# A change to a kernel

A Trainium2 kernel in raw Bass. Each change is traced through the code before it is run; then its result is given, and at the end why.

## The inputs

The reference program's inputs, by name, type and shape:

~~~text
x: float32 [32, 128, 128]
ctx_1024: float32 [32, 128, 128]
L0_xattn_Wq: float32 [128, 128]
L0_xattn_bq: float32 [128]
L0_xattn_Wk: float32 [128, 128]
L0_xattn_bk: float32 [128]
L0_xattn_Wv: float32 [128, 128]
L0_xattn_bv: float32 [128]
L0_xattn_Wo: float32 [128, 128]
L0_xattn_bo: float32 [128]
L0_ffn_Win: float32 [128, 64]
L0_ffn_bin_: float32 [64]
L0_ffn_W1: float32 [64, 16]
L0_ffn_b1: float32 [64, 16]
L0_ffn_W2: float32 [64, 16]
L0_ffn_b2: float32 [64]
L0_ffn_Wout: float32 [64, 128]
L0_ffn_bout: float32 [128]
L1_xattn_ln_gamma: float32 [128]
L1_xattn_ln_beta: float32 [128]
L1_xattn_w_q: float32 [128, 1024]
L1_xattn_w_kv: float32 [128, 2048]
L1_xattn_w_out: float32 [1024, 128]
L1_xattn_b_out: float32 [128]
L1_xattn_gate: float32 [1]
L1_ffn_Wg: float32 [128, 8]
L1_ffn_bg: float32 [8]
L1_ffn_W1: float32 [8, 128, 512]
L1_ffn_b1: float32 [8, 512]
L1_ffn_W2: float32 [8, 512, 128]
L1_ffn_b2: float32 [8, 128]
~~~

## The kernel

This version passes the check below. Parts that the changes do not touch are left out, as marked.

~~~python
from contextlib import ExitStack
import concourse.bass as bass
from concourse import mybir
F32 = mybir.dt.float32
F32R = mybir.dt.float32r
F16 = mybir.dt.float16
I32 = mybir.dt.int32
U32 = mybir.dt.uint32
ALU = mybir.AluOpType
ACT = mybir.ActivationFunctionType
AX_X = mybir.AxisListType.X
P = 128
B = 32
J = 4
G = B // J
N = J * P
TOPK = 32
BLANK = -3.0e38
M, INNER = 64, 16
HT = M * INNER // P
HEADS, DH = 16, 64
QUADS = HEADS // 4 * J
E, HID = 8, 512
HC = HID // P
LN_EPS = 1e-5
GATE_EPS = 1e-12
LEAD = 2
# ... lines 28 to 32 left out
        self.eng, self.sem, self.gone_by = eng, sem, gone_by
        self.base, self.n, self.i, self.per, self.first = 0, 0, 0, 0, 0
    def loop(self, i, first, per):
        self.base += self.n
        self.i, self.first, self.per, self.n = i, first, per, 0
# ... lines 38 to 41 left out
    def did(self, ins):
        ins.then_inc(self.sem, 1)
        self.n += 1
    def after(self):
        self.eng.wait_ge(self.sem, self.i * self.per + (self.base - self.first * self.per + self.n))
# ... lines 47 to 49 left out
def build(nc, t, out):
    with ExitStack() as ctx:
        def sb(name, shape, dt=F32):
            return ctx.enter_context(nc.sbuf_tensor(name, shape, dt))
        def sem(name):
            return ctx.enter_context(nc.semaphore(name))
        x_all = sb("x_all", [P, G, N])
# ... lines 57 to 61 left out
        x32 = sb("x32", [P, N])
        xhi = sb("xhi", [P, N], F32R)
        xlo = sb("xlo", [P, N], F32R)
# ... lines 65 to 68 left out
        hid = sb("hid", [P, 8, N])
        w0raw = sb("w0raw", [P, 4, P])
        w0T = sb("w0T", [P, 3, P])
        wvo = sb("wvo", [P, P])
        ctxA = hid[:, 0, :]
        qA = hid[:, 1, :]
        kA = hid[:, 2, :]
        vA = hid[:, 3, :]
# ... lines 77 to 84 left out
        boA = sb("boA", [P, P])
        boB = sb("boB", [P, P])
        boC = sb("boC", [P, P])
        bo_in = sb("bo_in", [P, 3, P])
        vrows = sb("vrows", [8, P])
        w1row = sb("w1row", [HT, P])
        b1row = sb("b1row", [HT, P])
        binrow = sb("binrow", [HT, P])
        w2row = sb("w2row", [HT, P])
        crow = sb("crow", [HT, P])
        moe_b1row = sb("moe_b1row", [E * HC, P])
        cols = sb("cols", [P, 64])
        VC, CC, W2C, B1C = 0, 8, 16, 24
        bcol = sb("bcol", [P, 2, P])
        win = sb("win", [P, M])
        w2o = sb("w2o", [P, HT, P])
        wout0 = sb("wout0", [M, P])
        wzhi = sb("wzhi", [P, HT * P], F32R)
        wzlo = sb("wzlo", [P, HT * P], F32R)
        gate = sb("gate", [P, 1])
        tgate = sb("tgate", [P, 1])
        mhi = sb("mhi", [P, HEADS * P], F32R)
        mlo = sb("mlo", [P, HEADS * P], F32R)
        vohi = sb("vohi", [P, HEADS * P], F32R)
        volo = sb("volo", [P, HEADS * P], F32R)
# ... lines 110 to 124 left out
        hhi, hlo = h16[:, 0, :, :], h16[:, 1, :, :]
        wg = sb("wg", [P, E])
        bg = sb("bg", [P, E])
        b2e = sb("b2e", [E, P])
# ... lines 129 to 143 left out
        zb = vp[:, :, :].rearrange("p j n -> p (j n)").rearrange("p (k n) -> p k n", n=N)
# ... lines 145 to 147 left out
        wq_raw = vflat[:, 0:1024]
        wkv_raw = vflat[:, 1024:3072]
        wo_raw = vflat[:, 3072:4096].rearrange("p (a n) -> p a n", n=P)
        qflat = qp[:, :, :].rearrange("p h n -> p (h n)")
        wT = [qflat[:, 1024 * k:1024 * (k + 1)].rearrange("p (a n) -> p a n", n=P) for k in range(3)]
        w1b = qflat[:, 3072:4096]
        wz32 = w2hi[:, :, :].rearrange("p a n -> p (a n)").bitcast(F32)[:, 0:1024]
        woutrep = w2lo[:, :, :].rearrange("p a n -> p (a n)").bitcast(F32)[:, 0:1024].rearrange("p (k n) -> p k n", n=P)
# ... lines 156 to 167 stand in the diff
        pool_own2 = sem("pool_own2")
        dve_own = sem("dve_own")
        act_own = sem("act_own")
        gone_by = sem("gone_by")
        set_pe = sem("set_pe")
        set_act = sem("set_act")
        set_dve = sem("set_dve")
        xn_ok = sem("xn_ok")
        xn_turned = sem("xn_turned")
        x32_ok = sem("x32_ok")
        xsplit_ok = sem("xsplit_ok")
        ctx_turned = sem("ctx_turned")
        ctxA_ok = sem("ctxA_ok")
        x_done = [sem(f"x_done{p}") for p in range(3)]
        a_q, a_k, a_v, a_s, a_t, a_o = map(sem, ("a_q", "a_k", "a_v", "a_s", "a_t", "a_o"))
        a_qe, a_ke, a_ve, a_se, a_te = map(sem, ("a_qe", "a_ke", "a_ve", "a_se", "a_te"))
# ... lines 184 to 186 left out
        b_z, b_r, b_o = map(sem, ("b_z", "b_r", "b_o"))
# ... lines 188 to 192 left out
        d_hi = sem("d_hi")
        d_h = sem("d_h")
        d_l1, d_g, d_l2, d_comb, d_store = map(sem, ("d_l1", "d_g", "d_l2", "d_comb", "d_store"))
        SIGNALS = {
            "pe": (xn_turned, ctx_turned, a_q, a_k, a_v, a_s, a_t, a_o, b_z, b_o, c_fed, c_s, c_t, c_pv,
                   d_lg, d_gt, d_b2, d_l1, d_l2),
            "act": (x32_ok, ctxA_ok, a_qe, a_ke, a_ve, a_se, a_te, a_exp, b_r, c_qe, c_exp, c_te, d_ex, d_g, d_gte,
                    d_hi),
            "dve": (xn_ok, xsplit_ok, a_first, a_p, c_ve, c_max, c_norm, c_csplit, d_lgs, d_gate,
                    d_init, d_comb, d_h, *x_done),
            "pool": (c_c32, e_split, ctx_kept, xb_ok),
        }
# ... lines 205 to 211 stand in the diff
            return a[:, P * j:P * (j + 1)]
        def bank(b):
            return ps[:, b, :]
# ... lines 215 to 221 left out
                FEEDS += [("q", s, 0), ("q", s, 1)]
            FEEDS += [("v", s, 0)]
# ... lines 224 to 232 stand in the diff
        def _(sp):
# ... lines 234 to 242 stand in the diff
                sp.dma_start(ctx_raw[:, :].rearrange("p (j d) -> p j d", j=J),
                             c_v[:, bass.ds(i, 1), :, :].rearrange("t a j d -> t (a j) d")).then_inc(ld_ctx, 16)
            def load_expert(e):
                sp.wait_ge(e_split, LEAD + e)
                sp.sem_inc(gone_by, 1)
                sp.dma_start(w1_raw[:, :].unsqueeze(1),
                             t["L1_ffn_W1"].rearrange("e p h -> p e h")[:, bass.ds(e, 1), :]).then_inc(ld_e, 16)
                sp.dma_start(w2_raw[:, :, :],
                             t["L1_ffn_W2"].rearrange("e (c p) n -> p e c n", p=P)[:, bass.ds(e, 1), :, :]
# ... lines 252 to 301 stand in the diff
            with sp.Fori(0, G) as i:
                sp.wait_ge(d_comb, LEAD + E * i + E)
                sp.sem_inc(gone_by, 1)
# ... lines 305 to 312 stand in the diff
            pool.memset(ident[:, :], 0.0).then_inc(pool_own, 1)
            pool.iota(iota_i[:, :], pattern=[[1, E]], base=0, channel_multiplier=0).then_inc(pool_own, 1)
            pool.wait_ge(pool_own, 2)
# ... lines 316 to 321 stand in the diff
                pool.tensor_tensor(x, x, bias[:, :].unsqueeze(1).to_broadcast([P, J, P]), ALU.add).then_inc(xb_ok, 1)
            def keep_ctx(i):
                pool.wait_ge(ctxA_ok, LEAD + i + 1)
                pool.tensor_copy(grp(ctxT_all, i), ctxA).then_inc(ctx_kept, 1)
            def split_expert(e):
# ... lines 327 to 333 left out
                pool.tensor_scalar(raw2, raw2, float(W2SCALE), None, ALU.mult).then_inc(pool_own, 1)
                pool.wait_ge(pool_own, 3 * e + 4)
                pool.tensor_copy(w2, raw2).then_inc(pool_own, 1)
                pool.tensor_tensor(l, raw, w.bitcast(F32), ALU.subtract).then_inc(pool_own2, 1)
                pool.wait_ge(pool_own, 3 * e + 5)
                pool.tensor_tensor(l2, raw2, w2, ALU.subtract).then_inc(e_split, 1)
            def a_step(g):
# ... lines 341 to 349 stand in the diff
                a_step(i + 1)
                split_expert(i)
            add_bias(G - 1, 2 * G, boB)
# ... lines 353 to 358 left out
            with pool.Fori(0, G - 1) as i:
                add_bias(i, C_NORM + 1 + i, boC)
                for j in range(J):
                    pool.wait_ge(c_s, LEAD + QUADS * i + 4 * j + 4)
                    pool.tensor_copy(blk(c32, j), blk(grp(ctxT_all, i + 1), j)).then_inc(c_c32, 1)
            add_bias(G - 1, C_NORM + G, boC)
        @block.tensor
        def _(pe):
            start(pe, "pe")
            def turn(dst, src, n=P, mark=None):
                ins = pe.transpose(dst, src, ident[0:n, 0:n])
                if mark is not None:
                    ins.then_inc(mark, 1)
            def split_mm(dst, wh, wl, ah, al, mark=None):
                pe.matmul(dst, wh, ah, start=True, stop=False)
                pe.matmul(dst, wh, al, start=False, stop=False)
                ins = pe.matmul(dst, wl, ah, start=False, stop=True)
                if mark is not None:
                    ins.then_inc(mark, 1)
            def turn_x(n, *free):
                pe.wait_ge(xn_ok, LEAD + n + 1)
                pe.wait_ge(x32_ok, LEAD + n)
                for s, v in free:
                    pe.wait_ge(s, LEAD + v)
                for j in range(J):
                    turn(blk(bank(TURN), j), blk(xn, j), mark=xn_turned if j == J - 1 else None)
            def turn_ctx(i, x_count):
                pe.wait_ge(ld_ctx, 16 * i + 16)
# ... lines 387 to 440 stand in the diff
                    pe.wait_ge(x_done[B_PH], LEAD + i)
                for j in js:
                    for k in range(HT):
                        ins = pe.matmul(blk(bank(2), j), blk(zb[:, k, :], j), w2o[:, k, :],
# ... lines 445 to 483 stand in the diff
                    left, right = (wT[0], wT[1]) if s < 4 else (wT[2], wo_raw)
# ... lines 485 to 496 stand in the diff
                def feed_bank(f):
                    if f < 2:
# ... lines 499 to 507 left out
                def feed_q(f):
# ... lines 509 to 511 left out
                    for k in range(2):
                        h = 4 * (s % 4) + 2 * a + k
                        w = slice(P * h, P * (h + 1))
                        split_mm(b[:, N // 2 * k:N // 2 * (k + 1)], mhi[:, w], mlo[:, w], xhi[:, c], xlo[:, c],
                                 mark=c_fed if k else None)
# ... lines 517 to 571 left out
            def logits(n):
                pe.wait_ge(x32_ok, LEAD + D_NORM + n + 1)
# ... lines 574 to 576 left out
            def d_step(i, first=False, last=False):
                def layer1(e):
                    for c in range(HC):
                        if e == 0:
                            pe.wait_ge(d_g, LEAD + E * HC * i)
                        else:
                            pe.wait_ge(d_g, LEAD + E * HC * i + HC * (e - 1) + c + 1)
                        w = slice(HID * e + P * c, HID * e + P * (c + 1))
                        split_mm(bank(c), w1hi[:, w], w1lo[:, w], xhi[:, :], xlo[:, :], mark=d_l1)
                def layer2(e):
                    pe.wait_ge(d_h, LEAD + E * i + e + 1)
                    pe.wait_ge(d_comb, LEAD + E * i + e - 1)
                    for j in range(J):
                        for c in range(HC):
# ... lines 591 to 594 left out
                            ins = pe.matmul(dst, blk(hlo[:, k, :], j), w2hi[:, w, :], start=False, stop=(c == HC - 1))
                    ins.then_inc(d_l2, 1)
                pe.wait_ge(xsplit_ok, LEAD + 2 * G + i + 1)
                for s in range(E + 1):
                    if s < E:
# ... lines 600 to 606 stand in the diff
                        ins.then_inc(d_gt, 1)
                    if s == 4 and not last:
# ... lines 609 to 615 stand in the diff
                        ins.then_inc(d_b2, 1)
                    if s == 5 and not last:
# ... lines 618 to 629 left out
        def _(act):
            start(act, "act")
            def empty_turn(n, aff, *freed):
                act.wait_ge(xn_turned, LEAD + n + 1)
                for s, v in freed:
                    act.wait_ge(s, LEAD + v)
                if aff:
                    act.activation(x32[:, :], bank(TURN), ACT.Identity, scale=cols[:, VC + 2:VC + 3],
                                   bias=cols[:, VC + 3:VC + 4]).then_inc(x32_ok, 1)
                else:
                    act.activation(x32[:, :], bank(TURN), ACT.Copy).then_inc(x32_ok, 1)
            def empty_ctx(g):
                act.wait_ge(ctx_turned, LEAD + g + 1)
                act.wait_ge(a_v, LEAD + g)
# ... lines 644 to 669 stand in the diff
                act.wait_ge(a_t, LEAD + g)
                for j in range(J):
                    ins = act.activation(blk(eA, j), blk(sA, j), ACT.Exp, bias=negA[:, j:j + 1])
                ins.then_inc(a_exp, 1)
            def a_turned(g):
                act.wait_ge(a_t, LEAD + g + 1)
                act.wait_ge(a_o, LEAD + g)
                act.activation(ptA, bank(6), ACT.Copy).then_inc(a_te, 1)
            def b_hidden(i, ks):
# ... lines 679 to 717 stand in the diff
            b_hidden(G - 1, range(HT))
            empty_turn(C_NORM, True, (b_z, HT * G), (xsplit_ok, G))
            def c_step(i, first=False, last=False, tail=False):
                for s in range(QUADS, QUADS + 3) if tail else range(QUADS):
                    for f, (kind, fs, a) in enumerate(FEEDS):
                        if fs == s and kind == "q":
                            h = 4 * (s % 4) + 2 * a
                            act.wait_ge(c_fed, LEAD + NF * i + f + 1)
                            act.activation(qp[:, h:h + 2, :].rearrange("p h n -> p (h n)"), bank(4 + f % 2),
                                           ACT.Copy).then_inc(c_qe, 1)
                    u = s - 1
                    if u < QUADS and (u >= 0 or not first):
# ... lines 730 to 732 left out
                        for a in range(4):
                            ins = act.activation(blk(pr[:, u % 4, :], a), blk(bank(u % 2), a), ACT.Exp, scale=-1.0,
                                                 bias=nmax[:, u % 4, a:a + 1], accum_out=psums[:, u % 4, a:a + 1])
                        ins.then_inc(c_exp, 1)
                    u = s - 3
                    if u < QUADS and (u >= 0 or not first):
# ... lines 739 to 741 left out
                        act.activation(pt[:, u % 2, :], bank(2 + u % 2), ACT.Copy).then_inc(c_te, 1)
# ... lines 743 to 752 left out
            def d_step(i, last):
                for e in range(E):
                    act.wait_ge(d_h, LEAD + E * i + e - 1)
                    for c in range(HC):
# ... lines 757 to 770 stand in the diff
                        gate_exp(i + 1)
# ... lines 772 to 774 left out
        def _(dve):
# ... lines 776 to 811 left out
            MOMENTS, RSTD, SCALE = 2 * J + 1, 11, J - 1
            NORM = MOMENTS + RSTD + SCALE
            def norm(src, n):
                moments(src)
                rstd()
                scale(src, n)
            def split_x(n):
                dve.wait_ge(x32_ok, LEAD + n + 1)
# ... lines 820 to 861 stand in the diff
                for r in range(TOPK // 8):
                    src = sA if r == 0 else work
                    for j in range(J):
                        own.did(dve.max(top8[:, r, j, :], blk(src, j)))
# ... lines 866 to 885 left out
            def a_update(g, xb_count):
                dve.wait_ge(a_o, LEAD + g + 1)
                dve.wait_ge(xb_ok, LEAD + xb_count)
                own.after()
                for j in range(J):
                    xj = blk(grp(x_all, g), j)
                    dve.scalar_tensor_tensor(xj, blk(bank(6), j), rA[:, j:j + 1], xj, ALU.mult,
                                             ALU.add).then_inc(x_done[A_PH], 1)
            def b_update(i, xb_count):
                dve.wait_ge(b_o, LEAD + i + 1)
                dve.wait_ge(xb_ok, LEAD + xb_count)
                x = grp(x_all, i)
                dve.tensor_tensor(x, x, bank(2), ALU.add).then_inc(x_done[B_PH], 1)
            def ab_step(i, more=True):
# ... lines 900 to 919 stand in the diff
            own.end_loop(G - 2)
            ab_step(G - 2, False)
            def split_ctx(src, j):
                own.did(dve.tensor_copy(blk(chi, j), src))
                own.after()
                dve.tensor_tensor(blk(clo, j), src, blk(chi, j).bitcast(F32), ALU.subtract).then_inc(c_csplit, 1)
# ... lines 926 to 936 left out
            def c_step(i, first=False, last=False, tail=False):
                nxt = None if tail else x_all[:, 0, :] if last else grp(x_all, i + 1)
                for s in range(QUADS, QUADS + 5) if tail else range(QUADS):
                    if s % 4 == 0 and (s >= 8 or not first):
# ... lines 941 to 945 left out
                        dve.tensor_tensor(xj, xj, bank(6)[:, 0:P], ALU.add).then_inc(x_done[C_PH], 1)
# ... lines 947 to 986 left out
            with dve.Fori(1, G - 1) as i:
                own.loop(i, 1, QUADS + 2 * NORM + 1 + 1 + J)
                c_step(i)
            own.end_loop(G - 2)
            c_step(G - 1, last=True)
# ... lines 992 to 999 stand in the diff
                dve.wait_ge(d_store, 16 * LEAD + 16 * i)
                dve.tensor_tensor(acc[:, :], grp(x_all, i), bank(6), ALU.add).then_inc(d_init, 1)
# ... lines 1002 to 1004 left out
            def gate_logits(n):
# ... lines 1006 to 1011 left out
                dve.tensor_tensor(lg[:, :, :], lg[:, :, :], bcast(lmax[:, :]), ALU.subtract).then_inc(d_lgs, 1)
# ... lines 1013 to 1048 left out
            def d_step(i, last):
                dve.wait_ge(d_gate, LEAD + i + 1)
                for s in range(1, E + 3):
# ... lines 1052 to 1058 left out
                    if s >= 3:
                        e = s - 3
                        dve.wait_ge(d_l2, LEAD + E * i + e + 1)
                        for j in range(J):
                            ins = dve.scalar_tensor_tensor(blk(acc, j), blk(bank(4 + e % 2), j), gw[:, j, e:e + 1],
# ... lines 1064 to 1079 left out
            gate_logits(0)
            gates(0)
# ... lines 1082 to 1088 stand in the diff
_INS = ['x', 'ctx_1024', 'L0_xattn_Wq', 'L0_xattn_bq', 'L0_xattn_Wk', 'L0_xattn_bk', 'L0_xattn_Wv', 'L0_xattn_bv',
        'L0_xattn_Wo', 'L0_xattn_bo', 'L0_ffn_Win', 'L0_ffn_bin_', 'L0_ffn_W1', 'L0_ffn_b1', 'L0_ffn_W2',
        'L0_ffn_b2', 'L0_ffn_Wout', 'L0_ffn_bout', 'L1_xattn_ln_gamma', 'L1_xattn_ln_beta', 'L1_xattn_w_q',
        'L1_xattn_w_kv', 'L1_xattn_w_out', 'L1_xattn_b_out', 'L1_xattn_gate', 'L1_ffn_Wg', 'L1_ffn_bg',
# ... lines 1093 to 1107 left out
~~~

## The check

Each version is built for the chip and then run in the instruction-level simulator with its race detector on. The run must end, and the outputs must be finite and agree with the reference within bounds. A version can fail by a data race, a semaphore race, a deadlock, NaN or inf, wrong values, a read of memory that it has not written, or a refusal by the build. The simulator fills memory that was never written with NaN and refuses most reads of bytes that still belong to an earlier tile.

## Change 1, to the kernel above

~~~diff
--- before.py
+++ after.py
@@ -156,12 +156,14 @@
         ps = ctx.enter_context(nc.psum_tensor("ps", [P, 8, N], F32))
         ld_w0 = sem("ld_w0")
         ld_rows = sem("ld_rows")
+        ld_small = sem("ld_small")
         ld_w = sem("ld_w")
+        ld_wo = sem("ld_wo")
         ld_e = sem("ld_e")
         e_split = sem("e_split")
         ctx_kept = sem("ctx_kept")
         xb_ok = sem("xb_ok")
-        ld_x = sem("ld_x")
+        ld_x = [sem(f"ld_x{k}") for k in range(3)]
         ld_ctx = sem("ld_ctx")
         ident_ok = sem("ident_ok")
         pool_own = sem("pool_own")
@@ -205,7 +207,7 @@
         def start(eng, who):
             for s in SIGNALS[who]:
                 eng.sem_inc(s, LEAD)
-        NW0, NROWS, NLW = 4, 23, 3
+        NW0, NROWS, NSMALL, NLW, NWO = 4, 14, 10, 3, P // INNER
         def grp(a, i):
             return a[:, bass.ds(i, 1), :].rearrange("p a n -> p (a n)")
         def blk(a, j):
@@ -224,9 +226,10 @@
         NF = len(FEEDS)
         def q_before(f):
             return sum(kind == "q" for kind, _, _ in FEEDS[:f])
-        SETUP_BANKS = (0, 1, 6)
+        SETUP_BANKS = (0, 1, 2)
         def four_heads(w, s):
             return w[:, :].rearrange("p (g a o n) -> p g a o n", g=2, a=4, o=2)[:, s % 4 // 2, :, s % 2, :]
+        Z_BANKS = (0, 1, 4)
         TURN = 7
         block = ctx.enter_context(nc.Block())
         @block.sync
@@ -234,9 +237,7 @@
             sp.sem_inc(d_store, 16 * LEAD)
             x_v = t["x"].rearrange("(g j) t d -> t g j d", j=J)
             c_v = t["ctx_1024"].rearrange("(g j) t d -> t g j d", j=J)
-            def load(i):
-                sp.dma_start(grp(x_all, i).rearrange("p (j d) -> p j d", j=J),
-                             x_v[:, bass.ds(i, 1), :, :].rearrange("t a j d -> t (a j) d")).then_inc(ld_x, 16)
+            def load_ctx(i):
                 if not isinstance(i, int):
                     sp.wait_ge(ctx_turned, LEAD + i)
                     sp.sem_inc(gone_by, 1)
@@ -252,50 +253,38 @@
                              .rearrange("p a c n -> p (a c) n")).then_inc(ld_e, 16)
                 sp.wait_ge(ld_e, 32 * e + 32)
                 sp.sem_inc(gone_by, 1)
-            load(0)
+            sp.dma_start(x_all[:, 0, :].rearrange("p (j d) -> p j d", j=J), x_v[:, 0, :, :]).then_inc(ld_x[0], 16)
             for k, name in enumerate(("L0_xattn_Wq", "L0_xattn_Wk", "L0_xattn_Wv", "L0_xattn_Wo")):
                 sp.dma_start(w0raw[:, k, :], t[name]).then_inc(ld_w0, 16)
+            load_ctx(0)
             def row(a):
                 return a.rearrange("(a n) -> a n", a=1)
-            n = 0
             for r, name in enumerate(("L0_xattn_bq", "L0_xattn_bk", "L1_xattn_ln_gamma", "L1_xattn_ln_beta",
                                       "L0_xattn_bv")):
                 sp.dma_start(vrows[r:r + 1, :], row(t[name])).then_inc(ld_rows, 16)
-                n += 1
             sp.dma_start(vrows[5:6, 0:M], row(t["L0_ffn_b2"])).then_inc(ld_rows, 16)
             sp.dma_start(vrows[5:6, M:P], row(t["L0_ffn_b2"])).then_inc(ld_rows, 16)
             for r in (6, 7):
                 sp.dma_start(vrows[r:r + 1, :], row(t["L0_xattn_bq"])).then_inc(ld_rows, 16)
-            n += 4
             flat = "(k q) h -> k (q h)"
             sp.dma_start(w1row[:, :], t["L0_ffn_W1"].rearrange(flat, k=HT)).then_inc(ld_rows, 16)
             sp.dma_start(b1row[:, :], t["L0_ffn_b1"].rearrange(flat, k=HT)).then_inc(ld_rows, 16)
             sp.dma_start(w2row[:, :], t["L0_ffn_W2"].rearrange(flat, k=HT)).then_inc(ld_rows, 16)
             sp.dma_start(binrow[:, 0:M // HT], t["L0_ffn_bin_"].rearrange("(k q) -> k q", k=HT)).then_inc(ld_rows, 16)
             sp.dma_start(moe_b1row[:, :], t["L1_ffn_b1"].rearrange("e (c p) -> (e c) p", p=P)).then_inc(ld_rows, 16)
-            for r, name in enumerate(("L0_xattn_bo", "L0_ffn_bout", "L1_xattn_b_out")):
-                sp.dma_start(bo_in[:, r, :], row(t[name]).to_broadcast([P, P])).then_inc(ld_rows, 16)
-            sp.dma_start(gate[:, :], row(t["L1_xattn_gate"]).to_broadcast([P, 1])).then_inc(ld_rows, 16)
-            sp.dma_start(bg[:, :], row(t["L1_ffn_bg"]).to_broadcast([P, E])).then_inc(ld_rows, 16)
-            sp.dma_start(wg[:, :], t["L1_ffn_Wg"]).then_inc(ld_rows, 16)
-            sp.dma_start(b2e[:, :], t["L1_ffn_b2"]).then_inc(ld_rows, 16)
-            sp.dma_start(win[:, :], t["L0_ffn_Win"]).then_inc(ld_rows, 16)
-            sp.dma_start(wout0[:, :], t["L0_ffn_Wout"]).then_inc(ld_rows, 16)
-            sp.dma_start(w1b, row(t["L0_ffn_W1"].rearrange("m h -> (m h)")).to_broadcast([P, M * INNER])).then_inc(ld_rows, 16)
-            n += 15
-            assert n + 0 == NROWS + 1, n
+            sp.dma_start(wq_raw, t["L1_xattn_w_q"]).then_inc(ld_w, 16)
+            sp.dma_start(wkv_raw, t["L1_xattn_w_kv"]).then_inc(ld_w, 16)
+            sp.dma_start(wo_raw, t["L1_xattn_w_out"].rearrange("(a p) n -> p a n", p=P)).then_inc(ld_w, 16)
+            sp.dma_start(x_all[:, 1, :].rearrange("p (j d) -> p j d", j=J), x_v[:, 1, :, :]).then_inc(ld_x[1], 16)
             wo4 = t["L0_ffn_Wout"].rearrange("(k q) n -> q k n", k=HT)
             for q in range(P // INNER):
                 sp.dma_start(woutrep[INNER * q:INNER * (q + 1), :, :],
-                             wo4[q:q + 1, :, :].to_broadcast([INNER, HT, P])).then_inc(ld_w, 16)
-            sp.dma_start(wq_raw, t["L1_xattn_w_q"]).then_inc(ld_w, 16)
-            sp.dma_start(wkv_raw, t["L1_xattn_w_kv"]).then_inc(ld_w, 16)
-            sp.dma_start(wo_raw, t["L1_xattn_w_out"].rearrange("(a p) n -> p a n", p=P)).then_inc(ld_w, 16)
+                             wo4[q:q + 1, :, :].to_broadcast([INNER, HT, P])).then_inc(ld_wo, 16)
+            sp.dma_start(x_all[:, 2:G, :].rearrange("p g (j d) -> p g j d", j=J), x_v[:, 2:G, :, :]).then_inc(ld_x[2], 16)
             with sp.Fori(1, G) as i:
-                sp.wait_ge(ld_x, 16 * i)
                 sp.wait_ge(ld_ctx, 16 * i)
                 sp.sem_inc(gone_by, 1)
-                load(i)
+                load_ctx(i)
                 load_expert(i - 1)
             load_expert(G - 1)
             out_v = out.rearrange("(g j) t d -> t g j d", j=J)
@@ -305,8 +294,6 @@
                 sp.dma_start(out_v[:, bass.ds(i, 1), :, :].rearrange("t a j d -> t (a j) d"),
                              acc[:, :].rearrange("p (j d) -> p j d", j=J)).then_inc(d_store, 16)
             sp.wait_ge(d_store, 16 * LEAD + 16 * G)
-        NROWS += 1
-        NLW += P // INNER
         @block.gpsimd
         def _(pool):
             start(pool, "pool")
@@ -316,6 +303,17 @@
             pool.affine_select(out=ident[:, :], in_=ident[:, :], compare_op=ALU.not_equal, fill=1.0, base=0,
                                pattern=[[-1, P]], channel_multiplier=1).then_inc(ident_ok, 1)
             pool.tensor_copy(iota[:, :], iota_i[:, :]).then_inc(ident_ok, 1)
+            def row(a):
+                return a.rearrange("(a n) -> a n", a=1)
+            for r, name in enumerate(("L0_xattn_bo", "L0_ffn_bout", "L1_xattn_b_out")):
+                pool.dma_start(bo_in[:, r, :], row(t[name]).to_broadcast([P, P])).then_inc(ld_small, 16)
+            pool.dma_start(gate[:, :], row(t["L1_xattn_gate"]).to_broadcast([P, 1])).then_inc(ld_small, 16)
+            pool.dma_start(win[:, :], t["L0_ffn_Win"]).then_inc(ld_small, 16)
+            pool.dma_start(w1b, row(t["L0_ffn_W1"].rearrange("m h -> (m h)")).to_broadcast([P, M * INNER])).then_inc(ld_small, 16)
+            pool.dma_start(wout0[:, :], t["L0_ffn_Wout"]).then_inc(ld_small, 16)
+            pool.dma_start(bg[:, :], row(t["L1_ffn_bg"]).to_broadcast([P, E])).then_inc(ld_small, 16)
+            pool.dma_start(wg[:, :], t["L1_ffn_Wg"]).then_inc(ld_small, 16)
+            pool.dma_start(b2e[:, :], t["L1_ffn_b2"]).then_inc(ld_small, 16)
             def add_bias(i, count, bias):
                 pool.wait_ge(xn_ok, LEAD + count)
                 x = grp(x_all, i).rearrange("p (j d) -> p j d", j=J)
@@ -341,9 +339,10 @@
                 keep_ctx(g + 1)
                 add_bias(g + 1, 2 * g + 2, boA)
                 if isinstance(g, int):
-                    pool.wait_ge(set_dve, 12)
+                    pool.wait_ge(set_dve, 13)
                 add_bias(g, 2 * g + 3, boB)
             keep_ctx(0)
+            pool.wait_ge(set_dve, 3)
             add_bias(0, 1, boA)
             a_step(0)
             with pool.Fori(0, G - 2) as i:
@@ -387,54 +386,45 @@
                 pe.wait_ge(x32_ok, LEAD + x_count)
                 for j in range(J):
                     turn(blk(bank(TURN), j), blk(ctx_raw, j), mark=ctx_turned if j == J - 1 else None)
-            pe.wait_ge(ident_ok, 2)
-            pe.wait_ge(ld_w0, 16 * NW0)
-            for k, w in enumerate((0, 1, 3)):
-                turn(blk(bank(0), k), w0raw[:, w, :], mark=set_pe if k == 2 else None)
-            pe.wait_ge(set_dve, 1)
-            pe.wait_ge(ld_rows, 16 * NROWS)
-            cb = bank(1)
-            turn(cb[:, VC:VC + 8], vrows[:, :], 8)
-            turn(cb[:, CC:CC + 8], crow[:, :], 8)
-            turn(cb[:, W2C:W2C + 8], w2row[:, :], 8)
-            turn(cb[:, B1C:B1C + 32], moe_b1row[:, :], 32, mark=set_pe)
-            pe.wait_ge(set_act, 2)
-            pe.wait_ge(set_dve, 2)
-            pe.matmul(blk(bank(2), 0), w0raw[:, 2, :], w0T[:, 2, :], start=True, stop=True)
-            pe.matmul(blk(bank(2), 1), bcol[:, 0, :], w0T[:, 2, :], start=True, stop=True)
-            pe.matmul(blk(bank(2), 2), bcol[0:M, 1, :], wout0[:, :], start=True, stop=True).then_inc(set_pe, 1)
-            def a_front(g, x_count):
-                pe.wait_ge(x32_ok, LEAD + x_count)
-                pe.wait_ge(a_ke, LEAD + g)
-                pe.matmul(bank(3), w0T[:, 0, :], x32[:, :], start=True, stop=True).then_inc(a_q, 1)
+            def a_key(g):
+                pe.wait_ge(a_qe, LEAD + g)
                 pe.wait_ge(ctxA_ok, LEAD + g + 1)
+                pe.matmul(bank(3), w0T[:, 1, :], ctxA, start=True, stop=True).then_inc(a_k, 1)
+            def a_value(g):
                 pe.wait_ge(a_ve, LEAD + g)
+                pe.wait_ge(ctxA_ok, LEAD + g + 1)
                 for j in range(J):
                     ins = pe.matmul(blk(bank(4), j), blk(ctxA, j), wvo[:, :], start=True, stop=True)
                 ins.then_inc(a_v, 1)
+            def a_query(g, x_count):
+                pe.wait_ge(x32_ok, LEAD + x_count)
+                pe.wait_ge(a_ke, LEAD + g + 1)
+                pe.matmul(bank(3), w0T[:, 0, :], x32[:, :], start=True, stop=True).then_inc(a_q, 1)
+            def a_scores(g):
                 pe.wait_ge(a_qe, LEAD + g + 1)
-                pe.matmul(bank(3), w0T[:, 1, :], ctxA, start=True, stop=True).then_inc(a_k, 1)
-                pe.wait_ge(a_ke, LEAD + g + 1)
                 pe.wait_ge(a_se, LEAD + g)
                 for j in range(J):
                     ins = pe.matmul(blk(bank(5), j), blk(qA, j), blk(kA, j), start=True, stop=True)
                 ins.then_inc(a_s, 1)
-            def a_back(g):
+            def a_turn(g):
                 pe.wait_ge(a_p, LEAD + J * g + J)
                 pe.wait_ge(x_done[A_PH], LEAD + J * g)
                 for j in range(J):
                     turn(blk(bank(6), j), blk(eA, j), mark=a_t if j == J - 1 else None)
+            def a_attend(g):
                 pe.wait_ge(a_te, LEAD + g + 1)
                 pe.wait_ge(a_ve, LEAD + g + 1)
                 for j in range(J):
                     ins = pe.matmul(blk(bank(6), j), blk(ptA, j), blk(vA, j), start=True, stop=True)
                 ins.then_inc(a_o, 1)
-            def b_hidden(i):
+            def b_hidden(i, v_count):
                 pe.wait_ge(xsplit_ok, LEAD + i + 1)
                 for k in range(HT):
-                    pe.wait_ge(b_r, LEAD + HT * i + max(k - 1, 0))
+                    pe.wait_ge(b_r, LEAD + HT * i + max(k - 2, 0))
+                    if k == 2:
+                        pe.wait_ge(a_ve, LEAD + v_count)
                     w = slice(P * k, P * (k + 1))
-                    split_mm(bank(k % 2), wzhi[:, w], wzlo[:, w], xhi[:, :], xlo[:, :], mark=b_z)
+                    split_mm(bank(Z_BANKS[k % 3]), wzhi[:, w], wzlo[:, w], xhi[:, :], xlo[:, :], mark=b_z)
             def b_out(i, js):
                 if js[0] == 0:
                     pe.wait_ge(b_r, LEAD + HT * i + HT)
@@ -445,39 +435,70 @@
                                         start=(k == 0), stop=(k == HT - 1))
                 if js[-1] == J - 1:
                     ins.then_inc(b_o, 1)
-            def ahead(g, more):
+            def ab_step(i, more=True):
+                g = i + 1
+                b_hidden(i, g + 1)
                 if more:
-                    turn_x(2 * g + 1)
-                    turn_ctx(g + 1, 2 * g + 2)
-                    a_front(g + 1, 2 * g + 2)
-                    turn_x(2 * g + 2, (ctxA_ok, g + 2))
+                    turn_ctx(g + 1, 2 * g + 1)
+                b_out(i, (0,))
+                if more:
+                    a_key(g + 1)
+                a_turn(g)
+                b_out(i, (1,))
+                a_attend(g)
+                if more:
+                    a_value(g + 1)
+                b_out(i, (2,))
+                if more:
+                    turn_x(2 * g + 1, (ctxA_ok, g + 2))
+                b_out(i, (3,))
+                if more:
+                    a_query(g + 1, 2 * g + 2)
+                    a_scores(g + 1)
+                    turn_x(2 * g + 2)
                 else:
                     turn_x(2 * g + 1)
-            def ab_step(i, more=True):
-                b_hidden(i)
-                b_out(i, (0, 1))
-                a_back(i + 1)
-                b_out(i, (2, 3))
-                ahead(i + 1, more)
-            pe.wait_ge(set_act, 3)
+            pe.wait_ge(ident_ok, 2)
+            pe.wait_ge(ld_w0, 16 * NW0)
+            for k, w in enumerate((0, 1, 3)):
+                turn(blk(bank(0), k), w0raw[:, w, :], mark=set_pe if k == 2 else None)
             turn_x(0)
             turn_ctx(0, 1)
-            a_front(0, 1)
+            pe.wait_ge(set_act, 1)
+            pe.matmul(blk(bank(2), 0), w0raw[:, 2, :], w0T[:, 2, :], start=True, stop=True).then_inc(set_pe, 1)
+            pe.wait_ge(ld_rows, 16 * NROWS)
+            cb = bank(1)
+            turn(cb[:, VC:VC + 8], vrows[:, :], 8)
+            turn(cb[:, W2C:W2C + 8], w2row[:, :], 8)
+            turn(cb[:, B1C:B1C + 32], moe_b1row[:, :], 32)
+            pe.wait_ge(set_dve, 1)
+            turn(cb[:, CC:CC + 8], crow[:, :], 8, mark=set_pe)
+            a_key(0)
+            pe.wait_ge(set_act, 2)
+            a_value(0)
+            a_query(0, 1)
+            pe.wait_ge(set_dve, 2)
+            pe.wait_ge(ld_small, 16 * NSMALL)
+            pe.matmul(blk(bank(2), 1), bcol[:, 0, :], w0T[:, 2, :], start=True, stop=True)
+            pe.matmul(blk(bank(2), 2), bcol[0:M, 1, :], wout0[:, :], start=True, stop=True).then_inc(set_pe, 1)
+            a_scores(0)
             pe.wait_ge(ld_w, 16 * NLW)
             for k in range(3):
                 for half in range(2):
                     s = 2 * k + half
                     b = SETUP_BANKS[s % 3]
+                    if s == 2:
+                        pe.wait_ge(set_dve, 3)
                     if s >= 3:
                         pe.wait_ge(set_act, s + 1)
                     for a in range(4):
                         src = (wq_raw if k == 0 else wkv_raw[:, 1024 * (k - 1):1024 * k])
                         turn(blk(bank(b), a), blk(src, 4 * half + a), mark=set_pe if a == 3 else None)
-            for s in range(8):
+            def per_head(s):
                 b = SETUP_BANKS[s % 3]
                 pe.wait_ge(set_act, min(9, 7 + s))
                 if s >= 3:
-                    pe.wait_ge(set_dve, 5 + s - 3)
+                    pe.wait_ge(set_dve, 6 + s - 3)
                 for a in range(4):
                     h = 8 * (s % 4 // 2) + 2 * a + s % 2
                     r = DH * (h % 2)
@@ -485,12 +506,26 @@
                     ins = pe.matmul(blk(bank(b), a), left[r:r + DH, h // 2, :], right[r:r + DH, h // 2, :],
                                     start=True, stop=True)
                 ins.then_inc(set_pe, 1)
-            a_back(0)
-            ahead(0, True)
+            turn_ctx(1, 1)
+            a_key(1)
+            a_turn(0)
+            a_attend(0)
+            a_value(1)
+            for s in range(3):
+                per_head(s)
+            turn_x(1, (ctxA_ok, 2))
+            a_query(1, 2)
+            a_scores(1)
+            for s in range(3, 5):
+                per_head(s)
+            turn_x(2)
+            for s in range(5, 8):
+                per_head(s)
+            pe.wait_ge(set_dve, 13)
             with pe.Fori(0, G - 2) as i:
                 ab_step(i)
             ab_step(G - 2, False)
-            b_hidden(G - 1)
+            b_hidden(G - 1, G)
             b_out(G - 1, (0, 1, 2, 3))
             turn_x(C_NORM)
             def c_step(i, first=False, last=False, tail=False):
@@ -600,7 +635,7 @@
                         layer1(s)
                     if s == 0 and not first:
                         layer2(-1)
-                    if s == 1:
+                    if s == 2:
                         pe.wait_ge(d_gate, LEAD + i + 1)
                         for j in range(J):
                             ins = pe.transpose(bank(6)[0:E, P * j:P * (j + 1)], gw[:, j, :], ident[:, :])
@@ -609,7 +644,7 @@
                         turn_x(D_NORM + 1 + i)
                     if s >= 2:
                         layer2(s - 2)
-                    if s == 2:
+                    if s == 3:
                         pe.wait_ge(d_gte, LEAD + i + 1)
                         for j in range(J):
                             ins = pe.matmul(blk(bank(6), j), gT[:, P * j:P * (j + 1)], b2e[:, :], start=True, stop=True)
@@ -644,26 +679,22 @@
                 act.wait_ge(a_k, LEAD + g)
                 act.wait_ge(ctx_kept, LEAD + g)
                 act.activation(ctxA, bank(TURN), ACT.Copy).then_inc(ctxA_ok, 1)
-            act.wait_ge(set_pe, 1)
-            act.activation(w0T[:, :, :].rearrange("p a n -> p (a n)"), bank(0)[:, 0:3 * P], ACT.Copy).then_inc(set_act, 1)
-            act.wait_ge(set_pe, 2)
-            act.activation(cols[:, 0:B1C + 32], bank(1)[:, 0:B1C + 32], ACT.Copy).then_inc(set_act, 1)
-            act.wait_ge(ld_rows, 16 * NROWS)
-            act.activation(tgate[:, :], gate[:, :], ACT.Tanh).then_inc(act_own, 1)
-            act.wait_ge(set_pe, 3)
-            act.activation(wvo[:, :], blk(bank(2), 0), ACT.Copy).then_inc(set_act, 1)
-            def a_front(g):
+            def a_key(g):
+                act.wait_ge(a_k, LEAD + g + 1)
+                act.wait_ge(a_s, LEAD + g)
+                act.activation(kA, bank(3), ACT.Identity, bias=cols[:, VC + 1:VC + 2]).then_inc(a_ke, 1)
+            def a_value(g):
+                act.wait_ge(a_v, LEAD + g + 1)
+                act.wait_ge(a_o, LEAD + g)
+                act.activation(vA, bank(4), ACT.Copy).then_inc(a_ve, 1)
+            def a_query(g):
                 act.wait_ge(a_q, LEAD + g + 1)
                 act.wait_ge(a_s, LEAD + g)
                 act.activation(qA, bank(3), ACT.Identity, bias=cols[:, VC:VC + 1]).then_inc(a_qe, 1)
-                act.wait_ge(a_k, LEAD + g + 1)
-                act.activation(kA, bank(3), ACT.Identity, bias=cols[:, VC + 1:VC + 2]).then_inc(a_ke, 1)
+            def a_scores(g):
                 act.wait_ge(a_s, LEAD + g + 1)
                 act.wait_ge(a_exp, LEAD + g)
                 act.activation(sA, bank(5), ACT.Copy, scale=P ** -0.5).then_inc(a_se, 1)
-                act.wait_ge(a_v, LEAD + g + 1)
-                act.wait_ge(a_o, LEAD + g)
-                act.activation(vA, bank(4), ACT.Copy).then_inc(a_ve, 1)
             def a_exps(g):
                 act.wait_ge(a_first, LEAD + g + 1)
                 act.wait_ge(a_se, LEAD + g + 1)
@@ -679,39 +710,66 @@
                 act.wait_ge(b_o, LEAD + i)
                 for k in ks:
                     act.wait_ge(b_z, LEAD + HT * i + k + 1)
-                    act.activation(zb[:, k, :], bank(k % 2), ACT.Relu, bias=cols[:, CC + k:CC + k + 1]).then_inc(b_r, 1)
-            def ahead(g, more, *freed):
+                    act.activation(zb[:, k, :], bank(Z_BANKS[k % 3]), ACT.Relu, bias=cols[:, CC + k:CC + k + 1]).then_inc(b_r, 1)
+            def ab_step(i, more=True):
+                g = i + 1
+                b_hidden(i, range(0, 4))
+                a_exps(g)
+                b_hidden(i, range(4, HT))
                 if more:
+                    empty_ctx(g + 1)
+                    a_key(g + 1)
+                a_turned(g)
+                if more:
+                    a_value(g + 1)
                     empty_turn(2 * g + 1, False, (xsplit_ok, g))
-                    empty_ctx(g + 1)
-                    a_front(g + 1)
-                    empty_turn(2 * g + 2, False, (a_q, g + 2), *freed)
+                    a_query(g + 1)
+                    a_scores(g + 1)
+                    empty_turn(2 * g + 2, False, (a_q, g + 2), (b_z, HT * i + HT))
                 else:
-                    empty_turn(2 * g + 1, False, (xsplit_ok, g), *freed)
-            def ab_step(i, more=True):
-                b_hidden(i, range(0, 4))
-                a_exps(i + 1)
-                b_hidden(i, range(4, HT))
-                a_turned(i + 1)
-                ahead(i + 1, more, (b_z, HT * i + HT))
+                    empty_turn(2 * g + 1, False, (xsplit_ok, g), (b_z, HT * i + HT))
+            act.wait_ge(set_pe, 1)
+            act.activation(w0T[:, :, :].rearrange("p a n -> p (a n)"), bank(0)[:, 0:3 * P], ACT.Copy).then_inc(set_act, 1)
             empty_turn(0, False)
             empty_ctx(0)
-            a_front(0)
+            act.wait_ge(set_pe, 2)
+            act.activation(wvo[:, :], blk(bank(2), 0), ACT.Copy).then_inc(set_act, 1)
+            act.wait_ge(set_pe, 3)
+            act.activation(cols[:, 0:B1C + 32], bank(1)[:, 0:B1C + 32], ACT.Copy).then_inc(set_act, 1)
+            act.wait_ge(set_act, 3)
+            a_key(0)
+            a_value(0)
+            a_query(0)
+            a_scores(0)
+            act.wait_ge(ld_small, 16 * NSMALL)
+            act.activation(tgate[:, :], gate[:, :], ACT.Tanh).then_inc(act_own, 1)
             for s in range(6):
-                act.wait_ge(set_pe, 4 + s)
+                act.wait_ge(set_pe, 5 + s)
                 act.activation(wT[s // 2][:, 4 * (s % 2):4 * (s % 2) + 4, :].rearrange("p a n -> p (a n)"),
                                bank(SETUP_BANKS[s % 3]), ACT.Copy).then_inc(set_act, 1)
-            act.wait_ge(act_own, 1)
-            for s in range(8):
-                act.wait_ge(set_pe, 10 + s)
+            def per_head(s):
+                act.wait_ge(set_pe, 11 + s)
                 src = bank(SETUP_BANKS[s % 3]).rearrange("p (a n) -> p a n", n=P)
                 if s < 4:
                     act.activation(four_heads(mhi, s), src, ACT.Copy, scale=-1.0 / 8).then_inc(act_own, 1)
                 else:
                     act.activation(four_heads(vohi, s), src, ACT.Copy, scale=tgate[:, 0:1]).then_inc(act_own, 1)
+            act.wait_ge(act_own, 1)
             a_exps(0)
+            empty_ctx(1)
+            a_key(1)
             a_turned(0)
-            ahead(0, True)
+            a_value(1)
+            for s in range(3):
+                per_head(s)
+            empty_turn(1, False)
+            a_query(1)
+            a_scores(1)
+            for s in range(3, 5):
+                per_head(s)
+            empty_turn(2, False, (a_q, 2))
+            for s in range(5, 8):
+                per_head(s)
             with act.Fori(0, G - 2) as i:
                 ab_step(i)
             ab_step(G - 2, False)
@@ -757,14 +815,15 @@
                         act.wait_ge(d_l1, LEAD + E * HC * i + HC * e + c + 1)
                         act.activation(hid[:, HC * (e % 2) + c, :], bank(c), ACT.Gelu,
                                        bias=cols[:, B1C + HC * e + c:B1C + HC * e + c + 1]).then_inc(d_g, 1)
-                    k = slice(HC * (e % 2), HC * (e % 2 + 1))
-                    act.wait_ge(d_g, LEAD + E * HC * i + HC * (e + 1))
-                    act.wait_ge(d_l2, LEAD + E * i + e - 1)
-                    act.activation(hhi[:, k, :], hid[:, k, :], ACT.Copy).then_inc(d_hi, 1)
-                    if e == 1:
+                    if e == 2:
                         act.wait_ge(d_gt, LEAD + i + 1)
                         act.wait_ge(d_b2, LEAD + i)
                         act.activation(gT[:, :], bank(6)[0:E, :], ACT.Copy, scale=float(W2SCALE)).then_inc(d_gte, 1)
+                    if e < E - 1:
+                        k = slice(HC * (e % 2), HC * (e % 2 + 1))
+                        act.wait_ge(d_g, LEAD + E * HC * i + HC * (e + 1))
+                        act.wait_ge(d_l2, LEAD + E * i + e - 1)
+                        act.activation(hhi[:, k, :], hid[:, k, :], ACT.Copy).then_inc(d_hi, 1)
                     if e == 4 and not last:
                         empty_turn(D_NORM + 1 + i, False, (d_lg, i + 1))
                     if e == 6 and not last:
@@ -820,42 +879,6 @@
                 own.did(dve.tensor_copy(xhi[:, :], x32[:, :]))
                 own.after()
                 dve.tensor_tensor(xlo[:, :], x32[:, :], xhi[:, :].bitcast(F32), ALU.subtract).then_inc(xsplit_ok, 1)
-            dve.wait_ge(ld_rows, 16 * NROWS)
-            own.did(dve.tensor_tensor(crow[:, :].rearrange("k (q h) -> k q h", h=INNER),
-                                      w1row[:, :].rearrange("k (q h) -> k q h", h=INNER),
-                                      binrow[:, 0:M // HT].unsqueeze(2).to_broadcast([HT, M // HT, INNER]), ALU.mult))
-            own.after()
-            dve.tensor_tensor(crow[:, :], crow[:, :], b1row[:, :], ALU.add).then_inc(set_dve, 1)
-            dve.wait_ge(set_act, 2)
-            own.did(dve.tensor_copy(bcol[:, 0, :], cols[:, VC + 4:VC + 5].to_broadcast([P, P])))
-            dve.tensor_copy(bcol[0:M, 1, :], cols[0:M, VC + 5:VC + 6].to_broadcast([M, P])).then_inc(set_dve, 1)
-            dve.wait_ge(set_act, 3)
-            own.did(dve.tensor_tensor(boA[:, :], blk(bank(2), 1), bo_in[:, 0, :], ALU.add))
-            own.did(dve.tensor_tensor(boB[:, :], blk(bank(2), 2), bo_in[:, 1, :], ALU.add))
-            dve.wait_ge(act_own, 1)
-            own.did(dve.tensor_scalar(boC[:, :], bo_in[:, 2, :], tgate[:, 0:1], None, ALU.mult))
-            dve.wait_ge(ld_x, 16)
-            norm(x_all[:, 0, :], 0)
-            own.did(dve.tensor_tensor(wz32.rearrange("p (m h) -> p m h", h=INNER),
-                                      w1b.rearrange("p (m h) -> p m h", h=INNER),
-                                      win[:, :].unsqueeze(2).to_broadcast([P, M, INNER]), ALU.mult))
-            own.after()
-            own.did(dve.tensor_copy(wzhi[:, :], wz32))
-            own.after()
-            dve.tensor_tensor(wzlo[:, :], wz32, wzhi[:, :].bitcast(F32), ALU.subtract).then_inc(set_dve, 1)
-            dve.wait_ge(ld_w, 16 * NLW)
-            for k in range(HT):
-                ins = dve.tensor_scalar(w2o[:, k, :], woutrep[:, k, :], cols[:, W2C + k:W2C + k + 1], None, ALU.mult)
-            ins.then_inc(set_dve, 1)
-            for s in range(8):
-                dve.wait_ge(act_own, 2 + s)
-                src = bank(SETUP_BANKS[s % 3]).rearrange("p (a n) -> p a n", n=P)
-                if s < 4:
-                    dve.scalar_tensor_tensor(four_heads(mlo, s), src, -1.0 / 8, four_heads(mhi, s).bitcast(F32),
-                                             ALU.mult, ALU.subtract).then_inc(set_dve, 1)
-                else:
-                    dve.scalar_tensor_tensor(four_heads(volo, s), src, tgate[:, 0:1], four_heads(vohi, s).bitcast(F32),
-                                             ALU.mult, ALU.subtract).then_inc(set_dve, 1)
             def choose(g):
                 dve.wait_ge(a_se, LEAD + g + 1)
                 dve.sem_inc(gone_by, 1)
@@ -900,20 +923,64 @@
                 g = i + 1
                 choose(g)
                 if more:
-                    dve.wait_ge(ld_x, 16 * (i + 2) + 16)
                     norm(grp(x_all, i + 2), 2 * g + 1)
                 a_update(g, 2 * i + 2)
-                b_update(i, 2 * i + 3)
                 dve.wait_ge(x_done[A_PH], LEAD + J * g + J)
                 norm(grp(x_all, g), 2 * g + 2 if more else 2 * g + 1)
+                b_update(i, 2 * i + 3)
                 split_x(2 * g + 2 if more else 2 * g + 1)
+            dve.wait_ge(ld_x[0], 16)
+            norm(x_all[:, 0, :], 0)
+            dve.wait_ge(ld_rows, 16 * NROWS)
+            own.did(dve.tensor_tensor(crow[:, :].rearrange("k (q h) -> k q h", h=INNER),
+                                      w1row[:, :].rearrange("k (q h) -> k q h", h=INNER),
+                                      binrow[:, 0:M // HT].unsqueeze(2).to_broadcast([HT, M // HT, INNER]), ALU.mult))
+            own.after()
+            dve.tensor_tensor(crow[:, :], crow[:, :], b1row[:, :], ALU.add).then_inc(set_dve, 1)
+            dve.wait_ge(set_act, 3)
+            own.did(dve.tensor_copy(bcol[:, 0, :], cols[:, VC + 4:VC + 5].to_broadcast([P, P])))
+            dve.tensor_copy(bcol[0:M, 1, :], cols[0:M, VC + 5:VC + 6].to_broadcast([M, P])).then_inc(set_dve, 1)
+            dve.wait_ge(ld_small, 16 * NSMALL)
+            dve.wait_ge(set_pe, 4)
+            own.did(dve.tensor_tensor(boA[:, :], blk(bank(2), 1), bo_in[:, 0, :], ALU.add))
+            own.after()
+            dve.tensor_tensor(boB[:, :], blk(bank(2), 2), bo_in[:, 1, :], ALU.add).then_inc(set_dve, 1)
             choose(0)
-            dve.wait_ge(ld_x, 32)
+            own.did(dve.tensor_tensor(wz32.rearrange("p (m h) -> p m h", h=INNER),
+                                      w1b.rearrange("p (m h) -> p m h", h=INNER),
+                                      win[:, :].unsqueeze(2).to_broadcast([P, M, INNER]), ALU.mult))
+            own.after()
+            own.did(dve.tensor_copy(wzhi[:, :], wz32))
+            own.after()
+            dve.tensor_tensor(wzlo[:, :], wz32, wzhi[:, :].bitcast(F32), ALU.subtract).then_inc(set_dve, 1)
+            a_update(0, 1)
+            def per_head(s):
+                dve.wait_ge(act_own, 2 + s)
+                src = bank(SETUP_BANKS[s % 3]).rearrange("p (a n) -> p a n", n=P)
+                if s < 4:
+                    dve.scalar_tensor_tensor(four_heads(mlo, s), src, -1.0 / 8, four_heads(mhi, s).bitcast(F32),
+                                             ALU.mult, ALU.subtract).then_inc(set_dve, 1)
+                else:
+                    dve.scalar_tensor_tensor(four_heads(volo, s), src, tgate[:, 0:1], four_heads(vohi, s).bitcast(F32),
+                                             ALU.mult, ALU.subtract).then_inc(set_dve, 1)
+            dve.wait_ge(ld_wo, 16 * NWO)
+            for k in range(HT):
+                ins = dve.tensor_scalar(w2o[:, k, :], woutrep[:, k, :], cols[:, W2C + k:W2C + k + 1], None, ALU.mult)
+            ins.then_inc(set_dve, 1)
+            dve.wait_ge(ld_x[1], 16)
             norm(x_all[:, 1, :], 1)
-            a_update(0, 1)
+            for s in range(3):
+                per_head(s)
             dve.wait_ge(x_done[A_PH], LEAD + J)
             norm(x_all[:, 0, :], 2)
+            dve.wait_ge(act_own, 1)
+            own.did(dve.tensor_scalar(boC[:, :], bo_in[:, 2, :], tgate[:, 0:1], None, ALU.mult))
+            for s in range(3, 5):
+                per_head(s)
             split_x(2)
+            for s in range(5, 8):
+                per_head(s)
+            dve.wait_ge(ld_x[2], 16)
             with dve.Fori(0, G - 2) as i:
                 own.loop(i, 0, CHOOSE + 2 * NORM + 1)
                 ab_step(i)
@@ -992,8 +1059,13 @@
             c_step(G - 1, tail=True)
             def split_h(i, e):
                 k = slice(HC * (e % 2), HC * (e % 2 + 1))
-                dve.wait_ge(d_hi, LEAD + E * i + e + 1)
                 dve.wait_ge(d_l2, LEAD + E * i + e - 1)
+                if e < E - 1:
+                    dve.wait_ge(d_hi, LEAD + (E - 1) * i + e + 1)
+                else:
+                    dve.wait_ge(d_g, LEAD + E * HC * i + E * HC)
+                    own.did(dve.tensor_copy(hhi[:, k, :], hid[:, k, :]))
+                    own.after()
                 dve.tensor_tensor(hlo[:, k, :], hid[:, k, :], hhi[:, k, :], ALU.subtract).then_inc(d_h, 1)
             def acc_init(i):
                 dve.wait_ge(d_b2, LEAD + i + 1)
@@ -1082,7 +1154,7 @@
             use_gates()
             GATES = 2 + 3 + 2 * J + 1 + 2 + 1 + 1 + 1 + 1 + 1 + 1
             with dve.Fori(0, G - 1) as i:
-                own.loop(i, 0, GATES + NORM + 1)
+                own.loop(i, 0, GATES + NORM + 2)
                 d_step(i, False)
             own.end_loop(G - 1)
             d_step(G - 1, True)
~~~

### Trace

1. Hunks in order.
 - `ld_x` becomes three semaphores; `ld_small` and `ld_wo` are added.
 - Counts become NROWS 14, NSMALL 10, NLW 3, NWO 8.
 - `SETUP_BANKS` becomes (0,1,2); `Z_BANKS` (0,1,4) is new.
 - SP loads x in three DMAs, and only ctx and experts in its loop.
 - Pool issues ten small loads and waits `set_dve` 3 and 13.
 - PE, ACT and DVE: setup is interleaved with groups 0 and 1, and `ab_step` is reordered.
 - D phase: gate transposes move to s==2, the `b2e` matmul to s==3, and `gT` to e==2. DVE makes `hhi` for e==7, and the loop count is +2.

2. Load counts. `ld_rows`: 5 vrows, 2 halves of row 5, rows 6 and 7, then five row tiles make 14. `ld_small`: three `bo_in`, `gate`, `win`, `w1b`, `wout0`, `bg`, `wg`, `b2e` make 10. `ld_w`: 3. `ld_wo`: P//INNER = 8. All waits ask for the full total, which the Trainium skill's DMA page requires, since a partial value does not say which bytes have landed. `ld_x[k]` carries one DMA each, so 16 is exact.

3. Does every reader follow its load? `win` and `w1b` are read on DVE after its `ld_small` wait, `wout0` on PE after its own, `gate` on ACT after its own. `bg`, `wg` and `b2e` are used only after those waits. `woutrep` is read after `ld_wo`. x group 1 is normed after `ld_x[1]`, and groups 2.. after `ld_x[2]`, before the DVE loop. Pool touches x only after `xn_ok`, which follows the load through DVE.

4. `set_pe`: w0 turns 1, wvo matmul 2, cols 3, bias matmuls 4, six turns 5..10, heads 11..18. ACT waits 1, 2, 3, `5 + s`, `11 + s`; DVE waits 4. They agree.

5. `set_act`: w0T 1, wvo 2, cols 3, six wT copies 4..9. A turn with s>=3 reuses the bank of s-3, whose copy is s+1: exact. Head s reuses turn s+3's bank, copy 7+s: exact. Head 0 needs wT[0] and wT[1] first halves, 4 and 6, below 7; heads 2.. wait 9.

6. `set_dve`: crow 1, bcol 2, boB 3, wzlo 4, w2o 5, heads 6..13. Head s>=3 waits `6 + s - 3`, exactly the end of head s-3. Pool's 3 covers boA too, because `own.after()` stands before boB. The 13 precedes Pool's `split_expert`, which overwrites the memory of `wz32` and `woutrep`; both were read by 5.

7. Setup banks. Bank 2 holds wvo's product, read by ACT before `set_act` 2; PE waits 2 before writing blocks 1 and 2. DVE reads them after `set_pe` 4, and turn s==2 waits `set_dve` 3. Bank 1: is cols copied before turn s==1? PE's `a_query(0)` waits `a_ke` LEAD+1, and ACT's `a_key(0)` stands after `act.wait_ge(set_act, 3)`. Ordered. Bank 0 is covered by `set_act` 1.

8. Prologue progress. DVE norms group 0, PE turns x and ctx, ACT empties both. PE's wvo and cols follow; DVE's crow needs only `ld_rows`. `set_act` 3 gives bcol, then PE's bias matmuls, then boA and boB. `choose(0)` needs `a_se` 1, which ACT gives before the wT copies. PE's `a_key(1)` needs `empty_ctx(1)`: `ctx_kept` LEAD+1 from `keep_ctx(0)`, which stands before Pool's `set_dve` wait. SP's first trip needs `ctx_turned` LEAD+1 only.

9. Prologue, second half. `a_update(0, 1)` needs `a_o` 1 and `xb_ok` LEAD+1; both precede `turn_x(1)`. PE issues heads 0..2 before `turn_x(1)`, so ACT reaches them, while DVE does w2o, norm 1, heads 0..2. Head 3 needs `set_dve` 6: met. Norm 2 needs turn 1: met. `split_x(2)` needs `empty_turn(2)`, which follows heads 3 and 4 on ACT, as on PE. Heads 5..7 need 8, 9, 10, all before `split_x`. No cycle appears.

10. The A banks. Bank 3 takes key then query: `a_query` waits `a_ke` g+1, the next `a_key` waits `a_qe` g+1. `kA` is rewritten after `a_s` g, `vA` after `a_o` g. `sA` for g+1 needs `a_s` g+2, which PE issues after `a_turn(g)` has waited all four `a_p`, so `choose(g)` is over with the scores.

11. Bank 4 is now shared. In `ab_step(0)`, k=2 waits `a_ve` LEAD+2, so value 1 has been read. k=5 waits `b_r` 3, the read of k=2. `a_value(2)` stands after `b_out(i, (0,))`, which waits `b_r` HT. Last trip i=6: v_count 8, met. `b_hidden(G - 1, G)` also asks 8: values 0..7 exist. Could bank 2 of `b_out` meet setup reads? `pe.wait_ge(set_dve, 13)` closes it.

12. TURN and x32. `turn_ctx(g + 1, 2 * g + 1)` follows the read of x number 2g; `turn_x(2g+1)` waits `ctxA_ok` g+2. x number 2g+1 enters x32 after `xsplit_ok` g, number 2g+2 after `a_q` g+2. Moving `b_update` after the second norm leaves it before `split_x`, so its `b_o` wait still protects `xhi`. `xb_ok`: at i=0, 2 is (group 1, boA) and 3 is (group 0, boB); the order matches Pool's. At i=3, g=4, 8 and 9 match likewise.

13. D phase, e==7. ACT raises `d_hi` seven times a group; DVE waits `(E - 1) * i + e + 1`: at i=1, e=0, 8. For e==7 DVE waits all 32 `d_g`, and `d_l2` E*i+6 frees the slot of e==5. The copy is SBUF to SBUF, then `own.after()` before the subtract, as the vector page's warning on same-engine read-after-write asks. `d_h` then covers both for PE. Count: one extra `did`, hence `NORM + 2`. ACT's next `hhi` in that slot waits `d_l2` 8(i+1).

14. D phase, gates. ACT at e==2 waits `d_gt`, raised by PE at s==2 after `layer1(2)` and before `layer2(0)`: no cycle. PE's `b2e` at s==3 follows `layer2(1)` (the `if s >= 2` lines precede it), so it needs `d_h` E*i+2, from `split_h(i, 1)`. If DVE called `acc_init` before that split, it would hang; the call lies in lines 1052 to 1058, left out. The first use of `acc` is at s==3, which leaves room after `split_h(1)`. The printed lines show no cycle.

15. Memory aliases: `w1b` and `wT` lie in `qp`, used for heads only in C. `zb` overlays the raw weights, and ACT's first `zb` write follows its wait on `set_pe` 18. Placements of `sA` and `work` are left out, so they are not judged.

16. Nothing printed fails. The riskiest new access is bank 4, closed by `pe.wait_ge(a_ve, LEAD + v_count)` and the `b_r` HT wait. The remaining doubt is the unseen place of `acc_init`, where a hang would be met. The forecast is a pass.

Verdict before the run: it passes the check (chance of passing: 80 in 100).

### Result

The version passed the check.

## Why change 1 passed

A near version failed with a data race:

~~~text
PsumBankConflict: PSUM bank conflict (core 0): PE WRITE(ps) and the earlier Activation READ(ps) both use PSUM bank 0, partitions 0-31, and nothing orders them: the earlier instruction is Activation instruction #35 and engine PE is only synchronized with Activation instructions through #33.
Prior Instruction I-4210 : ACT Activation wait:S[set_pe]>=17 out=[dt.float32r@vohi_set+1024:[[2048, 128], [256, 4], [1, 128]]] in=[dt.float32@ps_set:[[4096, 128], [1, 512]], 0, dt.float32@tgate_set:[[1, 128], [1, 1]], 0] func=ActivationFunctionType.Copy  update:S[act_own]++1
[cut]
~~~

From that version to this one:

~~~diff
--- before.py
+++ after.py
@@ -522,4 +522,5 @@
             for s in range(5, 8):
                 per_head(s)
+            pe.wait_ge(set_dve, 13)
             with pe.Fori(0, G - 2) as i:
                 ab_step(i)
~~~

The weakest place is the hand-over from the setup heads to the first `ab_step`. `SETUP_BANKS` and `Z_BANKS` share banks 0 and 1: PE's heads 6 and 7 fill them, ACT and DVE read them, then `b_hidden(0, 2)` writes bank 0 at k=0 and bank 1 at k=1. Its own first wait, `xsplit_ok` LEAD+1, no longer helps, because `split_x(2)` now stands before DVE's heads 5 to 7. In the earlier kernel all eight DVE heads stood before `split_x(2)`, so that wait covered them.

The new cover is `pe.wait_ge(set_dve, 13)`. DVE signals are crow 1, bcol 2, boB 3, wzlo 4, w2o 5, heads 6 to 13, and DVE's head s waits `act_own` 2+s, so 13 also implies that ACT has read.

The near version differs only by that line. Its message names ACT I-4210, `set_pe` >= 17, output at `vohi_set`+1024: head 6, reading bank 0. The PE write is unnamed, likely `b_hidden` k=0. The deciding rule is the PSUM page's: two engines must not use one bank and quadrant at once, reads included; the checker enforces it here.

On a chip. No chip run of this version is shown, and a pass in the simulator leaves that open.

The trace in hindsight. The forecast was right. Step 11 met the deciding line but only for bank 2 of `b_out`; banks 0 and 1 of `b_hidden`, where the near version broke, were not tested, and step 16 ranked bank 4 riskiest. Step 6 counted 13 correctly.

Step 8 is false in "SP's first trip needs `ctx_turned` LEAD+1 only": that trip also waits `ld_ctx` 16, `e_split` LEAD and `ld_e` 32. None of them blocks it.

Step 14 rested on left-out lines for the place of `acc_init`; the result settles that it does not hang. Step 15 left `sA` and `work` unjudged, and its overlay of `zb` on the raw weights rests on left-out lines; the run found no fault there.

To carry over. When setup work is interleaved with the main loop, check each PSUM bank that both use: the loop's first write needs a wait covering the last setup read by every engine, and a signal moved earlier may no longer imply those reads.
